# A change to a kernel

A Trainium2 kernel in Tile for eight cores. Each change is traced through the code before it is run; then its result is given, and at the end why.

## The inputs

From the reference program:

~~~python
kernel_name = 'mk_flamingo_gated_d1_seqx_r4_d47246'
~~~

The reference program's inputs, by name, type and shape, before any split over the cores:

~~~text
x: bfloat16 [4, 1024, 256]
ctx_1024: bfloat16 [4, 64, 256]
g_xattn: bfloat16 [1]
g_ffn: bfloat16 [1]
L0_xattn_Wq: bfloat16 [256, 256]
L0_xattn_Wk: bfloat16 [256, 256]
L0_xattn_Wv: bfloat16 [256, 256]
L0_xattn_gru_wih: bfloat16 [768, 256]
L0_xattn_gru_whh: bfloat16 [768, 256]
L0_xattn_gru_bih: bfloat16 [768]
L0_xattn_gru_bhh: bfloat16 [768]
L0_xattn_slot_norm_w: bfloat16 [256]
L0_xattn_input_norm_w: bfloat16 [256]
L0_ffn_gate_w: bfloat16 [16, 256]
L0_ffn_up_w: bfloat16 [16, 1024, 256]
L0_ffn_up_b: bfloat16 [16, 1024]
L0_ffn_gw: bfloat16 [16, 1024, 256]
L0_ffn_gb: bfloat16 [16, 1024]
L0_ffn_down_w: bfloat16 [16, 256, 1024]
L0_ffn_down_b: bfloat16 [16, 256]
L0_ffn_sh_gate_w: bfloat16 [512, 256]
L0_ffn_sh_up_w: bfloat16 [512, 256]
L0_ffn_sh_down_w: bfloat16 [256, 512]
~~~

## The kernel

This version passes the check below. Parts that the changes do not touch are left out, as marked.

~~~python
import math
import concourse.bass as bass
import concourse.tile as tile
from concourse import mybir
from concourse.libnrt import PhysicalAddress, get_dma_mask_from_physical, logical_to_physical_core_id
BF = mybir.dt.bfloat16
F16 = mybir.dt.float16
F32 = mybir.dt.float32
U32 = mybir.dt.uint32
ALU = mybir.AluOpType
ACT = mybir.ActivationFunctionType
AX = mybir.AxisListType
ET = mybir.EngineType
RG = [list(range(8))]
CORES = ("core_a", "core_b", "hbm")
EDGES = (-16.02, -6.0, -3.0, -1.5, -0.5, 0.0, 0.4, 0.7, 0.9, 1.1, 1.3, 1.5, 1.8, 2.2, 3.0, 5.0, 9.0, 16.02)
ROUNDS = 5
CAP = 96
def input_shard_spec():
    return {
        "x": (None, CORES, None),
        "L0_ffn_up_w": (CORES, None, None),
        "L0_ffn_up_b": (CORES, None),
        "L0_ffn_gw": (CORES, None, None),
        "L0_ffn_gb": (CORES, None),
        "L0_ffn_down_w": (CORES, None, None),
        "L0_ffn_down_b": (CORES, None),
    }
def kernel(tc, ins, outs):
    nc = tc.nc
    hd = nc.dram_tensor("hd_rows", [4096, 256], F16)
    dd = [nc.dram_tensor(f"dd_rows{e}", [4096, 256], BF) for e in range(3)]
    with tc.sbuf_pool(name="cst", bufs=1) as P, tc.sbuf_pool(name="wk", bufs=2) as W, \
            tc.psum_pool(name="ps", bufs=1) as PS:
        with tc.manual_schedule(engines={ET.PE, ET.Activation, ET.DVE, ET.Pool, ET.SP}):
            body(tc, nc, ins, outs[0], hd, dd, P, W, PS)
def body(tc, nc, ins, out, hd, dd, P, W, PS):
    V, A, G, T, S = nc.vector, nc.scalar, nc.gpsimd, nc.tensor, nc.sync
    BUFS = {"r": 2, "z": 2, "hn": 2, "m": 1, "wt": 1}
    def ps(tag, shape, dt=F32):
        return PS.tile(shape, dt, tag=tag, name=f"ps_{tag}", bufs=BUFS[tag])
    def after(d, target, why):
        tc.add_manual_dep(d.ins, target.ins.name, mybir.DependencyInfo(
            mybir.DependencyClass.Sync, mybir.DependencyReason.DATA), reason=why)
    def rowsplit(ap):
        return ap.rearrange("(c p) f -> p c f", p=128)
    ctx_sb = P.tile([128, 2, 256], BF, name="ctx_sb")
    S.dma_start(out=ctx_sb[:], in_=ins["ctx_1024"][:, :, :].rearrange("(i j) m f -> (j m) i f", i=2))
    x_sb = P.tile([128, 4, 256], BF, name="x_sb")
    for i in range(2):
        S.dma_start(out=x_sb[:, 2 * i:2 * i + 2, :], in_=ins["x"][2 * i:2 * i + 2, :, :].rearrange("b p f -> p b f"))
    wk_sb = P.tile([128, 2, 256], BF, name="wk_sb")
    A.dma_start(out=wk_sb[:], in_=rowsplit(ins["L0_xattn_Wk"][:, :]))
    wq_sb = P.tile([128, 2, 256], BF, name="wq_sb")
    A.dma_start(out=wq_sb[:], in_=rowsplit(ins["L0_xattn_Wq"][:, :]))
    wih_sb = P.tile([128, 6, 256], BF, name="wih_sb")
    whh_sb = P.tile([128, 6, 256], BF, name="whh_sb")
    wv_sb = P.tile([128, 2, 256], BF, name="wv_sb")
    rows = P.tile([4, 128], BF, name="rows")
    rowsb = P.tile([12, 128], BF, name="rowsb")
# ... lines 61 to 67 left out
    bhn_row = P.tile([1, 256], BF, name="bhn_row")
    S.dma_start(out=bhn_row[:], in_=ins["L0_xattn_gru_bhh"][512:768].rearrange("(o f) -> o f", o=1))
    g_row = P.tile([1, 2], BF, name="g_row")
    S.dma_start(out=g_row[0:1, 0:1], in_=ins["g_xattn"][:].rearrange("(o f) -> o f", o=1))
    S.dma_start(out=g_row[0:1, 1:2], in_=ins["g_ffn"][:].rearrange("(o f) -> o f", o=1))
    gate_sb = P.tile([16, 256], BF, name="gate_sb")
    S.dma_start(out=gate_sb[:], in_=ins["L0_ffn_gate_w"][:, :])
    shg_sb = P.tile([128, 4, 256], BF, name="shg_sb")
    shu_sb = P.tile([128, 4, 256], BF, name="shu_sb")
    shd_sb = P.tile([128, 2, 512], BF, name="shd_sb")
    S.dma_start(out=shg_sb[:], in_=rowsplit(ins["L0_ffn_sh_gate_w"][:, :]))
    S.dma_start(out=shu_sb[:], in_=rowsplit(ins["L0_ffn_sh_up_w"][:, :]))
    rows2 = P.tile([32, 128], BF, name="rows2")
    db_row = P.tile([128, 2, 256], BF, name="db_row")
    raww = P.tile([128, 2, 2, 8, 256], BF, name="raww", tag="big0")
    upw, gww = raww[:, 0], raww[:, 1]
    dww = P.tile([128, 2, 2, 1024], BF, name="dww", tag="big2")
    wbf = P.tile([128, 512], BF, name="wbf")
    V.memset(wbf[:], 0.0)
    ones32 = P.tile([128, 128], F32, name="ones32")
    G.memset(ones32[:], 1.0)
    id32 = P.tile([128, 128], F32, name="id32")
    G.affine_select(out=id32[:], in_=ones32[:], compare_op=ALU.is_equal, fill=0.0, base=0,
                    pattern=[[-1, 128]], channel_multiplier=1)
    mhalf = P.tile([128, 8], F32, name="mhalf")
    G.memset(mhalf[:], -0.5)
    tiny = P.tile([128, 2], F32, name="tiny")
    V.memset(tiny[:], 0.0)
    A.activation(tiny[:, 0:1], tiny[:, 1:2], ACT.Tanh)
    onesc = P.tile([128, 1], F16, name="onesc")
    V.memset(onesc[:], 1.0)
    onesf = P.tile([128, 128], F16, name="onesf")
    G.memset(onesf[:], 1.0)
    onesbf = P.tile([128, 128], BF, name="onesbf")
    V.memset(onesbf[:], 1.0)
    idbf = P.tile([128, 128], BF, name="idbf")
    V.tensor_copy(idbf[:], id32[:])
    id16 = P.tile([128, 128], F16, name="id16")
    V.tensor_copy(id16[:], id32[:])
    idh16 = P.tile([128, 128], F16, name="idh16")
    V.tensor_scalar(idh16[:], id32[:], 0.5, None, op0=ALU.mult)
    ones1 = P.tile([1, 512], BF, name="ones1")
    V.memset(ones1[:], 1.0)
    def keep_warm(n, tag="wt"):
        p = ps(tag, [128, 512])
        for _ in range(n):
            T.matmul(p[:], lhsT=wbf[:, 0:128], rhs=wbf[:], start=True, stop=True)
    keep_warm(7)
    junk = P.tile([128, 256], BF, name="junk")
    cs = P.tile([128, 2], F32, name="cs")
    for i in range(2):
        V.scalar_tensor_tensor(junk[:], ctx_sb[:, i, :], 1.0, ctx_sb[:, i, :], op0=ALU.mult, op1=ALU.mult, accum_out=cs[:, i:i + 1])
    vc = P.tile([128, 2], F32, name="vc")
    V.tensor_scalar(vc[:], cs[:], 1.0 / 256, 1e-6, op0=ALU.mult, op1=ALU.add)
    cr = P.tile([128, 2], F32, name="cr")
    G.tensor_tensor(cr[:], vc[:], mhalf[:, 0:2], op=ALU.pow)
    st6 = P.tile([128, 4, 6], F32, name="st6")
    mv = P.tile([128, 4, 2], F32, name="mv")
# ... lines 126 to 129 left out
    vx5t = P.tile([128, 4], F32, name="vx5")
    vx5 = vx5t[:]
    V.tensor_scalar(vx5, mv[:, :, 1], 1e-5, None, op0=ALU.add)
    rstdt = P.tile([128, 4], F32, name="rstd")
    rstd = rstdt[:]
    G.tensor_tensor(rstd, vx5, mhalf[:, 0:4], op=ALU.pow)
    wihT = P.tile([128, 2, 768], BF, name="wihT")
    whhT = P.tile([128, 2, 768], BF, name="whhT")
    def gruT(src, c, tag):
        p = ps(tag, [128, 6, 128], BF)
        for q in range(6):
            T.transpose(p[:, q, :], src[:, q, 128 * c:128 * (c + 1)], idbf[:])
        return p[:].rearrange("p q f -> p (q f)")
    pn = P.tile([128, 2, 256], F16, name="pn")
    for i in range(2):
        A.activation(pn[:, i, :], ctx_sb[:, i, :], ACT.Identity, scale=cr[:, i:i + 1])
    gq = P.tile([128, 2, 256], F16, name="gq")
    for c in range(2):
# ... lines 148 to 151 left out
    cols = P.tile([128, 16], F32, name="cols")
    wslot16 = P.tile([128, 2], F32, name="wslot16")
# ... lines 154 to 159 left out
    A.copy(cols[:, 0:4], pr[:])
    A.activation(wslot16[:], cols[:, 0:2], ACT.Copy, scale=0.0625)
    pnT = P.tile([128, 2, 256], F16, name="pnT")
    for c in range(2):
        A.activation(pnT[:, c, :], pp[c][:], ACT.Identity, scale=cols[:, 2 + c:3 + c])
    pwv = ps("wt", [128, 2, 256], BF)
    for c in range(2):
        for q in range(2):
            T.transpose(pwv[:, c, 128 * q:128 * (q + 1)], wv_sb[:, q, 128 * c:128 * (c + 1)], idbf[:])
    wvT = P.tile([128, 2, 256], BF, name="wvT")
    A.copy(wvT[:].rearrange("p c f -> p (c f)"), pwv[:].rearrange("p c f -> p (c f)"))
    at = P.tile([128, 2, 256], F16, name="at")
    for c in range(2):
        p = ps("z", [128, 256])
        for j in range(2):
            T.matmul(p[:], lhsT=gq[:, j, 128 * c:128 * (c + 1)], rhs=pnT[:, j, :], start=j == 0, stop=j == 1)
        A.activation(at[:, c, :], p[:], ACT.Identity, scale=wslot16[:, c:c + 1])
    s0 = P.tile([128, 4, 256], F16, name="s0")
    for b in range(4):
        V.tensor_scalar(s0[:, b, :], x_sb[:, b, :], mv[:, b, 0:1], rstd[:, b:b + 1], op0=ALU.subtract, op1=ALU.mult)
    ms0 = P.tile([128, 4], F32, name="ms0")
# ... lines 181 to 183 left out
    rs = W.tile([128, 4], F32, name="rs")
    G.tensor_tensor(rs[:], ms0[:], mhalf[:, 0:4], op=ALU.pow)
    sl0 = P.tile([128, 2, 512], F16, name="sl0")
    p0 = [ps("r", [128, 2, 256], F16) for q in range(2)]
    for b in range(2):
        for c in range(2):
            T.transpose(p0[0][:, c, 128 * b:128 * (b + 1)], s0[:, b, 128 * c:128 * (c + 1)], id16[:])
    pwih = [gruT(wih_sb, 0, "hn")]
    for b in range(2):
        for c in range(2):
            T.transpose(p0[1][:, c, 128 * b:128 * (b + 1)], s0[:, 2 + b, 128 * c:128 * (c + 1)], id16[:])
    VT = P.tile([128, 2, 256], F16, name="VT")
# ... lines 196 to 203 left out
    xT = P.tile([128, 2, 512], BF, name="xT")
    sl = sl0
    brz = P.tile([128, 4], F32, name="brz")
    tg = P.tile([128, 2], F32, name="tg")
    zh = P.tile([128, 2, 2], F16, name="zh")
    G.memset(zh[:], 0.0)
    eps4 = P.tile([1, 4], F32, name="eps4")
    G.memset(eps4[:], 1024e-6)
    ablk = P.tile([128, 2, 2, 128], F16, name="ablk")
    G.memset(ablk[:], 0.0)
    vp = P.tile([128, 2, 768], F16, name="vp")
    def zero_piece(k):
        e, i = k // 4, k % 4
        return S.dma_start(out=dd[e][1024 * i:1024 * (i + 1), :].rearrange("(p k a) f -> p k (a f)", p=128, k=4),
                           in_=wbf[:].unsqueeze(1).to_broadcast([128, 4, 512]))
    shgT = P.tile([128, 2, 512], BF, name="shgT")
    shuT = P.tile([128, 2, 512], BF, name="shuT")
    shdT = P.tile([128, 4, 256], BF, name="shdT")
    ugT = P.tile([128, 2, 2, 2, 1024], BF, name="ugT", tag="big3")
    upT, gwT = ugT[:, 0], ugT[:, 1]
    dwT = P.tile([128, 2, 8, 256], BF, name="dwT")
# ... lines 225 to 256 left out
    def values(i):
        for n0, n1 in ((0, 512), (512, 768)):
            p = ps("r" if n0 == 0 else "z", [128, 512])
            for j in range(2):
                T.matmul(p[:, 0:n1 - n0], lhsT=VT[:, j, 128 * i:128 * (i + 1)], rhs=wihT[:, j, n0:n1], start=j == 0, stop=j == 1)
            (V.tensor_copy if i == 0 else A.copy)(vp[:, i, n0:n1], p[:, 0:n1 - n0])
    gw18 = P.tile([128, 2, 18], BF, name="gw18")
    gsq = P.tile([128, 2, 16], BF, name="gsq")
    ax = P.tile([128, 4, 18], F32, name="ax")
    wsum = P.tile([128, 16], F32, name="wsum")
    nrm = P.tile([128, 16], F32, name="nrm")
    lsend = P.tile([128, 8, 10], F32, name="lsend")
    def gate_weights():
        pgt = ps("wt", [128, 2, 16], BF)
        for c in range(2):
            T.transpose(pgt[:, c, :], gate_sb[:, 128 * c:128 * (c + 1)], idbf[0:16, 0:16])
        G.memset(gw18[:, :, 16:18], 1.0 / 256)
        V.tensor_copy(gw18[:, :, 0:16], pgt[:])
        V.scalar_tensor_tensor(gsq[:], gw18[:, :, 0:16], 1.01, gw18[:, :, 0:16], op0=ALU.mult, op1=ALU.mult)
    nsq = P.tile([128, 18], F32, name="nsq")
# ... lines 277 to 290 left out
    def gate_norms():
        phalf = P.tile([128, 16], F32, name="phalf")
        G.memset(phalf[:], 0.5)
        G.tensor_tensor(nrm[:], nsq[:, 0:16], phalf[:], op=ALU.pow)
        G.tensor_copy(lsend[:, :, 8:10], nrm[:].rearrange("p (s e) -> p s e", e=2))
    def fill(name, tag="wt", eng=A.copy):
        return filler(name, tag, eng)
    sq = None
    rc = {}
    for it in range(3):
        pm = ps("m", [128, 512])
        psc = pm[:, 0:256].rearrange("p (b m) -> p b m", b=4)
        if it > 0:
# ... lines 304 to 307 left out
            ms = W.tile([128, 4], F32, name="ms")
            V.tensor_scalar(ms[:], pm[:, 256:260], 1.0 / 256, 1e-6, op0=ALU.mult, op1=ALU.add)
            rs = W.tile([128, 4], F32, name="rs")
# ... lines 311 to 314 left out
        def hid(tag, f0, c, bias):
            p = ps(tag, [128, 512])
            for j in range(2):
                T.matmul(p[:], lhsT=whhT[:, j, f0 + 128 * c:f0 + 128 * (c + 1)], rhs=sl[:, j, :], start=j == 0, stop=j == 1 and not bias)
            if bias:
                T.matmul(p[:], lhsT=bhn_row[0:1, 128 * c:128 * (c + 1)], rhs=ones1[:], start=False, stop=True)
            return p
        if it == 0:
            pwih.append(gruT(wih_sb, 1, "hn"))
            prb = ps("wt", [128, 12], BF)
            T.transpose(prb[:], rowsb[:], idbf[0:12, 0:12])
        else:
            if it == 1:
                gate_sums()
            else:
                routing_consts_a(rc, P, V, id32)
            gr = [hid("r", 0, 0, False)]
            if it == 1:
                keep_warm(2)
        sc = W.tile([128, 4, 64], F32, name="sc")
        pt = []
        for i in range(2):
            V.tensor_mul(sc[:, 2 * i:2 * i + 2], psc[:, 2 * i:2 * i + 2], rs[:, 2 * i:2 * i + 2].unsqueeze(2).to_broadcast([128, 2, 64]))
        if it == 0:
            V.tensor_copy(wihT[:, 1, :], pwih[1])
# ... lines 340 to 343 left out
        st = W.tile([128, 4], F32, name="st")
        ex = W.tile([128, 2, 128], F16, name="ex")
# ... lines 346 to 349 left out
        ev = W.tile([128, 8, 4], F32, name="ev")
# ... lines 351 to 354 left out
        stb = W.tile([128, 2], F32, name="stb")
        V.tensor_scalar(stb[:], st[:, 0:2], -10.0 * math.log(2.0), None, op0=ALU.add)
        if it == 0:
            pwhh = [gruT(whh_sb, c, "hn") for c in range(2)]
            A.copy(whhT[:, 0, :], pwhh[0])
            V.tensor_copy(whhT[:, 1, :], pwhh[1])
# ... lines 361 to 365 left out
            V.tensor_scalar(brz[:], brz[:], 0.5, None, op0=ALU.mult)
            gr = [hid("r", 0, c, False) for c in range(2)]
            gn, gz = [], []
        else:
            if it == 1:
                routing_consts_pool(rc, P, G, ones32)
                gate_norms()
            else:
                routing_consts_b(rc, P, V, id32)
            gr.append(hid("r", 0, 1, False))
            fill(("u", 0, 0) if it == 1 else ("d", 0, 1), "wt", V.tensor_copy)()
            gn = [hid("hn", 512, 0, True)]
        pu_ = ps("m", [128, 512])
        T.matmul(pu_[:, 0:4], lhsT=ones32[0:1, :], rhs=eps4[:], start=True, stop=False, skip_group_check=True)
        xe = W.tile([128, 2, 8], F32, name="xe")
        for i in range(2):
            cmb = A.activation(xe[:, i, :], ev[:, :, i], ACT.Exp, bias=stb[:, i:i + 1], scale=-1.0)
        zs = W.tile([128, 2, 8], F32, name="zs")
        zt = W.tile([128, 2], F32, name="zt")
# ... lines 385 to 389 left out
        for i in range(2):
            T.matmul(pu_[:, 2 * i:2 * i + 2], lhsT=ex[:, i, :], rhs=zh[:, i, :], start=False, stop=True, skip_group_check=True)
        ri = W.tile([128, 4], F16, name="ri")
        with nc.allow_low_precision(reason="fp16 normaliser feeds an fp16 matmul"):
            V.reciprocal(ri[:], pu_[:, 0:4])
        zi = W.tile([128, 2], F32, name="zi")
        V.reciprocal(zi[:], zt[:])
        rb = W.tile([128, 4, 64], F16, name="rb")
        V.tensor_copy(rb[:], ri[:].unsqueeze(2).to_broadcast([128, 4, 64]))
        e2 = W.tile([128, 2, 128], F16, name="e2")
        for i in range(2):
            V.tensor_scalar(e2[:, i, :], ex[:, i, :], zi[:, i:i + 1], None, op0=ALU.mult)
        gn.append(hid("hn", 512, 0 if it == 0 else 1, True))
        pR = pu_[:, 256:512].rearrange("p (i t) -> p i t", i=2)
        for i in range(2):
            T.matmul(pR[:, i, :], lhsT=rb[:, 2 * i:2 * i + 2, :].rearrange("p j m -> p (j m)"), rhs=id16[:], start=True, stop=True)
        if it == 0:
            gn.append(hid("hn", 512, 1, True))
        else:
            gz = [hid("z", 256, c, False) for c in range(2)]
        for j in range(2):
            V.tensor_mul(ablk[64 * j:64 * (j + 1), :, j, :], e2[64 * j:64 * (j + 1)], pR[64 * j:64 * (j + 1)])
        if it == 2:
            routing_consts_c(rc, P, V, id32)
        def gx(p, f0, first):
            for i in range(2):
                T.matmul(p[:, 256 * i:256 * (i + 1)], lhsT=vp[:, i, f0:f0 + 128], rhs=ablk[:, i].rearrange("p j t -> p (j t)"),
                         start=first and i == 0, stop=True, skip_group_check=True)
        loads = []
        if it == 0:
# ... lines 420 to 424 left out
            loads.append(S.dma_start(out=rows2[16:32, :], in_=ins["L0_ffn_gb"][:, :].rearrange("e (c p) -> (e c) p", p=128)))
            loads.append(S.dma_start(out=db_row[:], in_=ins["L0_ffn_down_b"][:, :].unsqueeze(0).to_broadcast([128, 2, 256])))
            loads.append(zero_piece(0))
        elif it == 1:
# ... lines 429 to 438 left out
        def act(name, p, func, bias, scale):
            t = W.tile([128, 512], F16, name=name, bufs=1)
            A.activation(t[:], p[:], func, bias=bias, scale=scale)
            return t
        for c in range(2):
            gx(gr[c], 128 * c, False)
        if it == 0:
            gz = [hid("z", 256, c, False) for c in range(2)]
        for c in range(2):
            gx(gz[c], 256 + 128 * c, False)
        tr = [act(f"tr{c}", gr[c], ACT.Tanh, brz[:, c:c + 1], 0.5) for c in range(2)]
        px_, u = [], []
# ... lines 451 to 456 left out
        for c in range(2):
            t = W.tile([128, 512], F16, name=f"u{c}", bufs=1)
            V.scalar_tensor_tensor(t[:], tr[c][:], 1.0, gn[c][:], op0=ALU.add, op1=ALU.mult)
            T.matmul(px_[c][:], lhsT=idh16[:], rhs=t[:], start=False, stop=True, skip_group_check=True)
        evs = [fill(win[0], "wt"), fill(win[1], "hn"), fill(win[2], "hn")]
        n_, zq, wq_ = [], [], []
        for c in range(2):
            tz = act(f"tz{c}", gz[c], ACT.Tanh, brz[:, 2 + c:3 + c], 0.5)
            n_.append(act(f"n{c}", px_[c], ACT.Tanh, cols[:, 8 + c:9 + c], 1.0))
            wc = W.tile([128, 512], F16, name=f"wc{c}", bufs=1)
# ... lines 467 to 469 left out
        nsl = W.tile([128, 2, 512], F16, name="sl")
# ... lines 471 to 473 left out
        sq = W.tile([128, 2, 512], F16, name="sq", bufs=1)
        if it == 2:
            xs = W.tile([128, 2, 512], F16, name="xs", bufs=1)
        zcs = [W.tile([128, 512], F16, name=f"zc{c}", bufs=1) for c in range(2)]
# ... lines 478 to 499 left out
        if it == 1:
            mx2 = P.tile([128, 4], F32, name="mx2")
            V.tensor_scalar(mx2[:], mv[:, :, 0], 2.0, None, op0=ALU.mult)
            tgc = P.tile([128, 3], F32, name="tgc")
# ... lines 504 to 520 left out
    v1 = P.tile([128, 4], F32, name="v1")
    V.scalar_tensor_tensor(v1[:], pq[:, :, 16], tg[:, 0:1], mx2[:], op0=ALU.mult, op1=ALU.add)
    v3 = P.tile([128, 4], F32, name="v3")
    V.scalar_tensor_tensor(v3[:], pss[:, 0, :], tgc[:, 2:3], vx5, op0=ALU.mult, op1=ALU.add)
    v2 = P.tile([128, 4], F32, name="v2")
    V.scalar_tensor_tensor(v2[:], v1[:], tgc[:, 0:1], pq[:, :, 16], op0=ALU.mult, op1=ALU.mult)
    v4 = P.tile([128, 4], F32, name="v4")
    V.scalar_tensor_tensor(v4[:], pss[:, 1, :], tgc[:, 1:2], v3[:], op0=ALU.mult, op1=ALU.add)
    v5 = P.tile([128, 4], F32, name="v5")
    V.tensor_add(v5[:], v4[:], v2[:])
    v6 = P.tile([128, 4], F32, name="v6")
    G.tensor_scalar(v6[:], v5[:], 1e-5, None, op0=ALU.max)
    r1 = P.tile([128, 4], F32, name="r1")
    G.tensor_tensor(r1[:], v6[:], mhalf[:, 0:4], op=ALU.pow)
    rl = P.tile([128, 4, 17], F32, name="rl")
    V.scalar_tensor_tensor(rl[:], pq[:, :, 0:17], tg[:, 0:1], ax[:, :, 0:17], op0=ALU.mult, op1=ALU.add)
    mw = P.tile([128, 4, 16], F32, name="mw")
    V.tensor_mul(mw[:], rl[:, :, 16:17].to_broadcast([128, 4, 16]), wsum[:].unsqueeze(1).to_broadcast([128, 4, 16]))
    V.tensor_sub(mw[:], rl[:, :, 0:16], mw[:])
    x1 = P.tile([128, 4, 256], F32, name="x1")
    def x1_rows(b):
        V.scalar_tensor_tensor(x1[:, b, :], pf[b // 2][:, b % 2, :], tg[:, 0:1], x_sb[:, b, :], op0=ALU.mult, op1=ALU.add)
    x1_rows(0)
    V.tensor_mul(lsend[:, :, 0:8].rearrange("p s (b e) -> p s b e", e=2),
                 mw[:].rearrange("p b (s e) -> p s b e", e=2),
                 r1[:].unsqueeze(1).unsqueeze(3).to_broadcast([128, 8, 4, 2]))
    L = P.tile([128, 8, 10], F32, name="L")
    with tc.collective(replica_groups=RG, shared_outs=[L[:]], sems=1) as cc:
        (sem,) = cc.sems
        inc = cc.remote_dma_broadcast_einops(L[:], lsend[:], remote_sem=sem, rearrange="R p S f -> S p R f")
        cc.wait_inc(sem, inc, acquire=[L[:]])
    nm1 = P.tile([128, 4], F32, name="nm1")
    V.scalar_tensor_tensor(nm1[:], rl[:, :, 16], -1.0, r1[:], op0=ALU.mult, op1=ALU.mult)
    h16 = P.tile([128, 4, 256], F16, name="h16")
    for b in range(1, 4):
        x1_rows(b)
    for b in range(4):
        if b < 2:
            A.activation(h16[:, b, :], x1[:, b, :], ACT.Identity, bias=nm1[:, b:b + 1], scale=r1[:, b:b + 1])
        else:
            G.tensor_scalar(h16[:, b, :], x1[:, b, :], r1[:, b:b + 1], nm1[:, b:b + 1], op0=ALU.mult, op1=ALU.add)
    plr = [ps("z", [128, 2, 128]) for _ in range(2)]
    lx = P.tile([128, 4, 8, 2, 8], F32, name="lx")
    for b in range(4):
        (V.tensor_copy if b % 2 == 0 else A.copy)(lx[:, b], L[:, :, 2 * b:2 * b + 2].unsqueeze(3).to_broadcast([128, 8, 2, 8]))
        T.transpose(plr[b // 2][:, b % 2, :], lx[:, b].rearrange("p r e j -> p (r e j)"), id32[:])
    keep_warm(6)
    lrt = P.tile([128, 512], F32, name="lrt")
    lr = lrt[:]
    A.copy(lrt[:, 0:256], plr[0][:].rearrange("p b t -> p (b t)"))
    pidx, it512, it32, scst, ustr, c17, crow, one32, _ = rc["pool"]
    jm2, em32, jm4 = rc["a"]
    j1, j0 = rc["b"]
    edw, k17, emat, esel = rc["c"]
    nj = P.tile([128, 2], F32, name="nj")
    nP = P.tile([128, 1], F32, name="nP")
    V.scalar_tensor_tensor(nj[:], em32[:], 1.0, L[:, 0, 8:10], op0=ALU.mult, op1=ALU.mult, accum_out=nP[:])
    t2 = W.tile([128, 2], F32, name="t2")
    V.tensor_scalar(t2[:], j0[:], nP[:, 0:1], None, op0=ALU.mult)
    edn = P.tile([128, 2, 17], F32, name="edn")
    V.tensor_scalar(edn[:], edw[:], nP[:, 0:1], None, op0=ALU.mult)
    V.tensor_copy(lrt[:, 256:512], plr[1][:].rearrange("p b t -> p (b t)"))
    scr = P.tile([128, 512], F16, name="scr")
    scrA = P.tile([128, 512], BF, name="scrA")
    hT16 = P.tile([128, 2, 512], F16, name="hT16")
    acs = P.tile([128, 4, 512], BF, name="acs")
    pend = []
    with tc.collective(replica_groups=RG, shared_outs=[hd[:, :]], sems=1) as cc:
        (sem,) = cc.sems
        inc = cc.remote_dma_broadcast_einops(hd[:, :].rearrange("(R b p) f -> p R b f", R=8, b=4), h16[:], remote_sem=sem, repeat="R p b f -> S p R b f")
        cc.wait_inc(sem, inc, acquire=[hd[:, :]])
    def hT_mm():
        pT = ps("hn", [128, 2, 512], F16)
        for c in range(2):
            for b in range(4):
                T.transpose(pT[:, c, 128 * b:128 * (b + 1)], h16[:, b, 128 * c:128 * (c + 1)], id16[:])
        def rest():
            A.copy(hT16[:].rearrange("p c f -> p (c f)"), pT[:].rearrange("p c f -> p (c f)"))
        return rest
    def shared_mm(f):
        pgg, pu = ps("z", [128, 512]), ps("hn", [128, 512])
        for j in range(2):
            T.matmul(pgg[:], lhsT=shgT[:, j, 128 * f:128 * (f + 1)], rhs=hT16[:, j, :], start=j == 0, stop=j == 1)
        for j in range(2):
            T.matmul(pu[:], lhsT=shuT[:, j, 128 * f:128 * (f + 1)], rhs=hT16[:, j, :], start=j == 0, stop=j == 1)
        def rest():
            sg_ = W.tile([128, 512], F16, name="silu")
            A.activation(sg_[:], pgg[:], ACT.Silu)
            if f == 3:
                V.tensor_mul(acs[:, f, :], pu[:], sg_[:])
                return
            su_ = W.tile([128, 512], F16, name="shup")
            A.copy(su_[:], pu[:])
            G.tensor_mul(acs[:, f, :], su_[:], sg_[:])
        return rest
    els = P.tile([128, 4], F32, name="els")
    Lv = L[:, :, 0:8].rearrange("p r (b e) -> p e r b", e=2)
    vals = P.tile([128, 2, 65], F16, name="vals")
    nvals = P.tile([128, 2, 65], F16, name="nvals")
    cnt = [P.tile([128, 2], F32, name=f"cnt{r % 2}") if r < 2 else None for r in range(2)]
    stp = P.tile([128, ROUNDS, 2], F32, name="stp")
    jt2 = P.tile([128, ROUNDS, 2], F32, name="jt2")
    lo0 = P.tile([128, 2], F32, name="lo0")
    wd0 = P.tile([128, 1], F32, name="wd0")
    junk2 = P.tile([128, 2, 17], F32, name="junk2")
    lo = None
    for r in range(ROUNDS):
        ct = cnt[r % 2]
        A.activation(scrA[:], lr, ACT.Sign, bias=t2[:, 1:2], accum_out=ct[:, 1:2])
        V.tensor_scalar(scr[:], lr, t2[:, 0:1], None, op0=ALU.is_ge, op1=ALU.add, accum_out=ct[:, 0:1])
        for rest in pend:
            rest()
        pend = []
        if r == ROUNDS - 1:
            nl = W.tile([128, 1], F32, name="nlast")
            V.scalar_tensor_tensor(nl[:], stp[:, r - 1, 0:1], kk[:, 0:1], lo[:, 0:1], op0=ALU.mult, op1=ALU.add)
            V.tensor_scalar(els[:, 2:4], esel[:], nl[:, 0:1], None, op0=ALU.mult)
            pls = ps("hn", [128, 4])
            T.matmul(pls[:], lhsT=ones32[:], rhs=els[:], start=True, stop=True)
            pc = ps("m", [128, 2, 16])
            for e in range(2):
                T.matmul(pc[:, e, :], lhsT=ones1[0:1, 0:128], rhs=crow[:], start=e == 0, stop=False, skip_group_check=True)
            c32 = W.tile([128, 2, 2, 8], F16, name="c32")
            V.tensor_mul(c32[:], jm4[:], ct[:].unsqueeze(1).unsqueeze(3).to_broadcast([128, 2, 2, 8]))
            T.matmul(pc[:].rearrange("p e q -> p (e q)"), lhsT=onesf[:], rhs=c32[:].rearrange("p e k j -> p (e k j)"),
                     start=False, stop=True, skip_group_check=True)
            evf = fill(("g", 1, 1), "wt")
            elb = P.tile([128, 4], F32, name="elb")
            V.tensor_copy(elb[:], pls[:])
            k32 = W.tile([128, 2, 16], F32, name="k32")
            kk2 = W.tile([128, 2], F32, name="kk2")
            for e in range(2):
                V.tensor_scalar(k32[:, e], pc[:, e], 511.5, None, op0=ALU.is_ge, op1=ALU.add, accum_out=kk2[:, e:e + 1])
            thr2 = P.tile([128, 2], F32, name="thr2")
            V.tensor_mul(thr2[:], kk2[:], elb[:, 0:2])
            V.tensor_add(thr2[:], thr2[:], elb[:, 2:4])
            break
        pc = ps("m", [128, 16])
        T.matmul(pc[:], lhsT=ones1[0:1, 0:128], rhs=crow[:], start=True, stop=False)
        c16 = W.tile([128, 16], F16, name="c16")
        V.tensor_mul(c16[:].rearrange("p (k j) -> p k j", k=2), jm2[:], ct[:].unsqueeze(2).to_broadcast([128, 2, 8]))
        T.matmul(pc[:], lhsT=emat[:].rearrange("p r e j -> p (r e j)"), rhs=c16[:], start=False, stop=True)
        if r == 0:
            pend.append(hT_mm())
        elif r < 4:
            pend.append(shared_mm(r - 1))
        if r != 2:
            keep_warm(2)
        if r == 1:
            G.tensor_scalar(stp[:, :, 0], c17[:], wd0[:, 0:1], None, op0=ALU.mult)
            G.tensor_scalar(stp[:, :, 1], stp[:, :, 0], -1.0, None, op0=ALU.mult)
            G.tensor_scalar(jt2[:, :, 0], stp[:, :, 0], j1[:, 0:1], None, op0=ALU.mult)
            G.tensor_scalar(jt2[:, :, 1], stp[:, :, 1], j1[:, 3:4], None, op0=ALU.mult)
            G.tensor_scalar(els[:, 0:2], esel[:], stp[:, ROUNDS - 1, 0:1], None, op0=ALU.mult)
        elif r > 1:
            nl = W.tile([128, 2], F32, name="nl")
            V.scalar_tensor_tensor(nl[:], stp[:, r - 1, :], kk[:, 0:1], lo[:], op0=ALU.mult, op1=ALU.add)
            lo = nl
        if 0 < r < ROUNDS - 1:
            l2 = W.tile([128, 2], F32, name="l2")
            V.tensor_add(l2[:], lo[:], jt2[:, r + 1, :])
        if r == 0:
            V.tensor_scalar(k17[:, 0:16], pc[:], 511.5, None, op0=ALU.is_ge)
            for k, acc in ((0, lo0[:, 0:1]), (1, wd0[:])):
                V.scalar_tensor_tensor(junk2[:, k, :], k17[:], 1.0, edn[:, k, :], op0=ALU.mult, op1=ALU.mult, accum_out=acc)
            V.tensor_scalar(lo0[:, 1:2], lo0[:, 0:1], -1.0, None, op0=ALU.mult)
            lo = lo0
            t2 = W.tile([128, 2], F32, name="t2")
            V.scalar_tensor_tensor(t2[:], j1[:, 1:3], wd0[:, 0:1], lo0[:], op0=ALU.mult, op1=ALU.add)
            continue
        k16 = W.tile([128, 16], F32, name="k16")
        kk = W.tile([128, 1], F32, name="kk")
        V.tensor_scalar(k16[:], pc[:], 511.5, None, op0=ALU.is_ge, op1=ALU.add, accum_out=kk[:])
        if r < ROUNDS - 1:
            t2 = W.tile([128, 2], F32, name="t2")
            V.scalar_tensor_tensor(t2[:], stp[:, r, :], kk[:, 0:1], l2[:], op0=ALU.mult, op1=ALU.add)
        if r == ROUNDS - 2:
            V.tensor_copy(vals[:, :, 32:64].rearrange("p e (r b) -> p e r b", r=8), Lv)
            V.tensor_copy(vals[:, :, 64], pidx[:].to_broadcast([128, 2]))
    evf()
    msk = P.tile([128, 2, 32], F16, name="msk")
    V.tensor_tensor(msk[:].rearrange("p e (r b) -> p e r b", r=8), Lv, thr2[:].unsqueeze(2).unsqueeze(3).to_broadcast([128, 2, 8, 4]), op=ALU.is_ge)
    pos = P.tile([128, 2, 32], F16, name="pos")
    pb = []
    V.tensor_tensor_scan(pos[:].rearrange("p e t -> p (e t)"), one32[:], msk[:].rearrange("p e t -> p (e t)"), 0.0, op0=ALU.mult, op1=ALU.add)
    for e in range(2):
        p = ps("m" if e == 0 else "hn", [128, 2])
        for k in range(2):
            T.matmul(p[:, k:k + 1], lhsT=ustr[:, k, :], rhs=pos[:, e, 31:32], start=True, stop=True)
        pb.append(p)
    idx, scor, xg = [], [], []
    pvs = []
    for e in range(2):
        gb_ = W.tile([128, 512], F16, name="geb")
        ge_ = W.tile([128, 512], F16, name="gee")
        V.tensor_scalar(vals[:, e, 0:32], pos[:, e, :], pb[e][:, 0:1], None, op0=ALU.add)
        V.tensor_scalar(gb_[:], it512[:], pb[e][:, 0:1], None, op0=ALU.is_ge)
        A.activation(nvals[:, e, :], vals[:, e, :], ACT.Copy, scale=-1.0)
        V.tensor_scalar(ge_[:], it512[:], pb[e][:, 1:2], None, op0=ALU.is_ge)
        if e == 0:
            evf = fill(("d", 1, 0), "hn")
        pv = ps("r" if e == 0 else "z", [128, 4, 65])
        for s in range(4):
            T.matmul(pv[:, s, :], lhsT=gb_[:, 128 * s:128 * (s + 1)], rhs=vals[:, e, :], start=True, stop=False)
            T.matmul(pv[:, s, :], lhsT=ge_[:, 128 * s:128 * (s + 1)], rhs=nvals[:, e, :], start=False, stop=True)
        if e == 1:
            keep_warm(3, "hn")
        cm = W.tile([128, 4, 32], F32, name="cm")
        V.tensor_tensor(cm[:], pv[:, :, 0:32], scst[:].unsqueeze(2).to_broadcast([128, 4, 32]), op=ALU.is_le)
        tt = P.tile([128, 4], F32, name=f"tt{e}")
        V.tensor_reduce(tt[:], cm[:], axis=AX.X, op=ALU.add)
        ix = P.tile([128, 4], U32, name=f"ix{e}")
        V.scalar_tensor_tensor(ix[:], tt[:], 128.0, pv[:, :, 64], op0=ALU.mult, op1=ALU.add)
        idx.append(ix)
        pvs.append((pv, tt))
        g = P.tile([128, 4, 256], F16, name=f"xg{e}")
        for s in range(4):
            G.indirect_dma_start(out=g[:, s, :], out_offset=None, in_=hd[:, :],
                                 in_offset=bass.IndirectOffsetOnAxis(ap=ix[:, s:s + 1], axis=0))
        xg.append(g)
        if e == 1:
            posv = pos[:, 1, :].rearrange("p (r b) -> p r b", r=8)
            e8 = P.tile([128, 8], F16, name="e8")
            V.memset(e8[:], 0.0)
            V.tensor_copy(e8[:, 1:8], posv[:, 0:7, 3])
            d8 = P.tile([128, 8], F16, name="d8")
            V.tensor_sub(d8[:], posv[:, :, 3], e8[:])
            pb8 = ps("hn", [128, 16])
            T.matmul(pb8[:, 0:8], lhsT=ustr[:, 0, :], rhs=d8[:], start=True, stop=True)
            T.matmul(pb8[:, 8:16], lhsT=onesf[:], rhs=d8[:], start=True, stop=True)
        evf()
        if e == 0:
            evf = shared_mm(3)
    evf = fill(("d", 1, 1), "wt")
    pr2 = ps("m", [128, 32], BF)
    T.transpose(pr2[:], rows2[:], idbf[0:32, 0:32])
    cols2 = P.tile([128, 32], F32, name="cols2")
    A.copy(cols2[:], pr2[:])
    cb32 = rc["cb"]
    cqs = []
    csend = P.tile([128, 8, 2], F32, name="csend")
    def one_hot(e):
        cq = P.tile([128, 4, 32], F32, name=f"cq{e}")
        V.tensor_tensor(cq[:], it32[:].unsqueeze(1).to_broadcast([128, 4, 32]), pvs[e][1][:].unsqueeze(2).to_broadcast([128, 4, 32]), op=ALU.is_equal)
        cqs.append(cq)
    def scores(e):
        cw = W.tile([128, 4, 32], F32, name="cw")
        V.tensor_mul(cw[:], cqs[e][:], pvs[e][0][:, :, 32:64])
        sl_ = P.tile([128, 4], F32, name=f"sl_{e}")
        V.tensor_reduce(sl_[:], cw[:], axis=AX.X, op=ALU.add)
        sc_ = P.tile([128, 4], F32, name=f"sc_{e}")
        A.activation(sc_[:], sl_[:], ACT.Tanh, scale=0.5)
        scor.append(sc_)
    b8 = P.tile([128, 8], F32, name="b8")
    V.scalar_tensor_tensor(b8[:], pb8[:, 0:8], -1.0, e8[:], op0=ALU.add, op1=ALU.subtract)
    rk16 = P.tile([128, 2, 32], F16, name="rk16")
    V.tensor_add(rk16[:, 0, :].rearrange("p (r b) -> p r b", r=8), posv, b8[:].unsqueeze(2).to_broadcast([128, 8, 4]))
    V.tensor_scalar(rk16[:, 1, :], rk16[:, 0, :], -1.0, None, op0=ALU.mult)
    prk = ps("r", [128, 4, 32])
    for q in range(4):
        T.matmul(prk[:, q, :], lhsT=gb_[:, 128 * q:128 * (q + 1)], rhs=rk16[:, 0, :], start=True, stop=False)
        T.matmul(prk[:, q, :], lhsT=ge_[:, 128 * q:128 * (q + 1)], rhs=rk16[:, 1, :], start=False, stop=True)
    mx8 = P.tile([128, 1], F32, name="mx8")
    V.tensor_reduce(mx8[:], pb8[:, 8:16], axis=AX.X, op=ALU.max)
    V.tensor_scalar(csend[:, :, 1], mx8[:].to_broadcast([128, 8]), CAP + 0.5, None, op0=ALU.is_ge)
    rk = P.tile([128, 4], F32, name="rk")
    tok1 = P.tile([128, 4, 32], F32, name="tok1")
    ixf = P.tile([128, 4], F32, name="ixf")
    def ranks():
        cw = W.tile([128, 4, 32], F32, name="cw")
        V.tensor_mul(cw[:], cqs[1][:], prk[:])
        V.tensor_reduce(rk[:], cw[:], axis=AX.X, op=ALU.add)
    def tokens():
        V.tensor_tensor(tok1[:], cb32[:].rearrange("p r b -> p (r b)").unsqueeze(1).to_broadcast([128, 4, 32]),
                        pvs[1][0][:, :, 64:65].to_broadcast([128, 4, 32]), op=ALU.add)
        V.scalar_tensor_tensor(ixf[:], pvs[1][1][:], 128.0, pvs[1][0][:, :, 64], op0=ALU.mult, op1=ALU.add)
    own8 = P.tile([128, 4, 8], F16, name="own8")
    rowc = P.tile([128, 4], U32, name="rowc")
    orank = P.tile([128, 4, 128], F16, name="orank")
    crv = P.tile([128, 8, 2], F32, name="crv")
    late = P.tile([128, 8, 768], BF, name="late", tag="big2")
    oh, p1t = late[:, :, 0:512], late[:, :, 512:768]
    flag = []
    def slot_codes_a():
        G.tensor_mul(tok1[:], tok1[:], cqs[1][:])
        with nc.allow_low_precision(reason="integers up to 512"):
            V.tensor_reduce(own8[:], tok1[:].rearrange("p s (r b) -> p s r b", r=8), axis=AX.X, op=ALU.add)
        for q in range(4):
            G.tensor_scalar(orank[:, q, :], it512[:, 0:128], rk[:, q:q + 1], None, op0=ALU.is_equal)
    def slot_codes_b():
        pcd = ps("m", [128, 8])
        for q in range(4):
            T.matmul(pcd[:], lhsT=orank[:, q, :], rhs=own8[:, q, :], start=q == 0, stop=q == 3)
        codes = V.tensor_scalar(csend[:, :, 0], pcd[:], -1.0, None, op0=ALU.add)
        cd = P.tile([128, 4], F32, name="cd")
        V.tensor_reduce(cd[:], own8[:], axis=AX.X, op=ALU.add)
        V.scalar_tensor_tensor(ixf[:], ixf[:], 1.0, cd[:], op0=ALU.add, op1=ALU.subtract)
        V.tensor_add(rowc[:], ixf[:], rk[:])
        for k in range(8, 12):
            after(zero_piece(k), codes, "when the queues are idle")
        with tc.collective(replica_groups=RG, shared_outs=[crv[:]], sems=1) as cc:
            (sem,) = cc.sems
            inc = cc.remote_dma_broadcast_einops(crv[:], csend[:], remote_sem=sem, rearrange="R p S f -> S p R f")
            cc.wait_inc(sem, inc, acquire=[crv[:]])
        fm = P.tile([128, 4], F32, name="fm")
        G.tensor_tensor(fm[:], crv[:, 0:4, 1], crv[:, 4:8, 1], op=ALU.add)
        G.tensor_tensor(fm[:, 0:2], fm[:, 0:2], fm[:, 2:4], op=ALU.add)
        fi = P.tile([128, 1], U32, name="fi")
        G.tensor_tensor(fm[:, 0:1], fm[:, 0:1], fm[:, 1:2], op=ALU.add)
        G.tensor_scalar(fi[:], fm[:, 0:1], 0.5, None, op0=ALU.is_ge)
        flag.append(nc.values_load(fi[0:1, 0:1], engines=[ET.Pool], min_val=0, max_val=1,
                                   skip_runtime_bounds_check_because="it is the result of a comparison"))
    acb = P.tile([128, 2, 8, 512], BF, name="acb", tag="big1")
    xgT = [P.tile([128, 2, 512], F16, name=f"xgT{e}") for e in range(2)]
    def gathered(e, h, tag):
        px = ps(tag, [128, 2, 256], F16)
        for s in range(2):
            for c in range(2):
                T.transpose(px[:, c, 128 * s:128 * (s + 1)], xg[e][:, 2 * h + s, 128 * c:128 * (c + 1)], id16[:])
        A.copy(xgT[e][:, :, 256 * h:256 * (h + 1)], px[:])
    def chunk(e, f, t0=0, n=512, tags=("r", "z")):
        pu, pgg = ps(tags[0], [128, 512]), ps(tags[1], [128, 512])
        for j in range(2):
            T.matmul(pgg[:, 0:n], lhsT=gwT[:, e, j, 128 * f:128 * (f + 1)], rhs=xgT[e][:, j, t0:t0 + n], start=j == 0, stop=j == 1)
        for j in range(2):
            T.matmul(pu[:, 0:n], lhsT=upT[:, e, j, 128 * f:128 * (f + 1)], rhs=xgT[e][:, j, t0:t0 + n], start=j == 0, stop=j == 1)
        sg_ = W.tile([128, 512], F16, name="silu")
        A.activation(sg_[:, 0:n], pgg[:, 0:n], ACT.Silu, bias=cols2[:, 16 + 8 * e + f:17 + 8 * e + f])
        V.scalar_tensor_tensor(acb[:, e, f, t0:t0 + n], pu[:, 0:n], cols2[:, 8 * e + f:8 * e + f + 1], sg_[:, 0:n], op0=ALU.add, op1=ALU.mult)
    sep = P.tile([128, 8], F32, name="sep")
    def down(e):
        scat = []
        for s in range(4):
            p = ps("hn", [128, 256])
            dbs = W.tile([128, 256], F16, name="dbs")
            V.tensor_scalar(dbs[:], db_row[:, e, :], scor[e][:, s:s + 1], None, op0=ALU.mult)
# ... lines 857 to 867 left out
    def fence(scat):
        w = G.memset(sep[:, 4:5], 0.0)
        for d in scat:
            after(w, d, "all rows are in place before they are sent")
    ysb = [P.tile([128, 4, 256], BF, name=f"ysb{e}") for e in range(2)]
    p0t = P.tile([128, 8, 4, 256], BF, name="part0", tag="big0")
    p2t = P.tile([128, 8, 4, 256], BF, name="part2", tag="big3")
    one_hot(0)
    gathered(0, 0, "m")
    keep_warm(2, "hn")
    scores(0)
    evf()
# ... lines 880 to 883 left out
    for h in range(2):
        for f in range(8):
            chunk(0, f, 256 * h, 256, ("r", "z") if f % 2 == 0 else ("hn", "wt"))
            if h == 0 and f == 3:
                gathered(0, 1, "m")
# ... lines 889 to 896 left out
    def token_one_hots(x):
        V.tensor_scalar(oh[:, x, :], it512[:], crv[:, x, 0:1], None, op0=ALU.is_equal)
    for f in range(2):
        chunk(1, f)
        token_one_hots(f)
    fence(down(0))
    fin = P.tile([128, 4, 256], BF, name="fin")
# ... lines 904 to 914 left out
    def more_rows(cc, sem):
        ov = P.tile([128, 4], F32, name="ov")
        G.tensor_scalar(ov[:], rk[:], CAP - 0.5, None, op0=ALU.is_ge)
        G.tensor_mul(ysb[1][:], ysb[1][:], ov[:].unsqueeze(2).to_broadcast([128, 4, 256]))
        for q in range(4):
            G.indirect_dma_start(out=dd[2][:, :], out_offset=bass.IndirectOffsetOnAxis(ap=idx[1][:, q:q + 1], axis=0),
# ... lines 921 to 929 left out
    for b in range(4):
        for f in range(4):
            T.matmul(sums[b][:], lhsT=acs[:, f, 128 * b:128 * (b + 1)], rhs=shdT[:, f, :], start=f == 0, stop=False)
    for b in range(4):
        V.tensor_add(p0t[:, 0:4, b, :], p0t[:, 0:4, b, :], p0t[:, 4:8, b, :])
        for r in range(4):
            T.matmul(sums[b][:], lhsT=idbf[:], rhs=p0t[:, r, b, :], start=False, stop=False)
    keep_warm(3)
    got = P.tile([128, 8, 1], F32, name="got")
    with tc.collective(replica_groups=RG, shared_outs=[p1t, p2t[:], acb[:], got[:]], sems=7) as cc:
# ... lines 940 to 948 left out
        def combine(b):
            for r in range(8):
                T.matmul(sums[b][:], lhsT=oh[0:CAP, r, 128 * b:128 * (b + 1)], rhs=p1t[0:CAP, r, :], start=False, stop=r == 7)
            return V.scalar_tensor_tensor(fin[:, b, :], sums[b][:], tg[:, 1:2], x1[:, b, :], op0=ALU.mult, op1=ALU.add)
        for b in range(4):
# ... lines 954 to 966 left out
def routing_consts_pool(rc, P, G, ones32):
    pidx = P.tile([128, 1], F32, name="pidx")
    G.iota(pidx[:], pattern=[[0, 1]], base=0, channel_multiplier=1, allow_small_or_imprecise_dtypes=True)
    it512 = P.tile([128, 512], F16, name="it512")
    G.iota(it512[:], pattern=[[1, 512]], base=0, channel_multiplier=0, allow_small_or_imprecise_dtypes=True)
    it32 = P.tile([128, 32], F32, name="it32")
    G.iota(it32[:], pattern=[[1, 32]], base=0, channel_multiplier=0, allow_small_or_imprecise_dtypes=True)
    scst = P.tile([128, 4], F32, name="scst")
    G.iota(scst[:], pattern=[[128, 4]], base=0, channel_multiplier=1, allow_small_or_imprecise_dtypes=True)
    ustr = P.tile([128, 2, 128], F16, name="ustr")
    for k, op in ((0, ALU.is_gt), (1, ALU.is_ge)):
        G.affine_select(out=ustr[:, k, :], in_=ones32[:], compare_op=op, fill=0.0, base=0, pattern=[[1, 128]], channel_multiplier=-1)
    c17 = P.tile([128, ROUNDS], F32, name="c17")
    for r in range(ROUNDS):
        G.memset(c17[:, r:r + 1], 17.0 ** -r)
    crow = P.tile([1, 16], BF, name="crow")
    G.memset(crow[0:1, 0:8], 0.0)
    G.memset(crow[0:1, 8:16], 2048.0)
    one32 = P.tile([128, 64], F16, name="one32")
    G.memset(one32[:], 1.0)
    G.memset(one32[:, 32:33], 0.0)
    edt = P.tile([128, 18], F32, name="edt")
    for k, v in enumerate(EDGES):
        G.memset(edt[:, k:k + 1], v)
    cb32 = P.tile([128, 8, 4], F32, name="cb32")
    G.iota(cb32[:], pattern=[[0, 8], [128, 4]], base=1, channel_multiplier=0, allow_small_or_imprecise_dtypes=True)
    rc["cb"] = cb32
    rc["pool"] = pidx, it512, it32, scst, ustr, c17, crow, one32, edt
def routing_consts_a(rc, P, V, id32):
    jm2 = P.tile([128, 2, 8], F32, name="jm2")
    jm32, jmh = jm2[:, 0], jm2[:, 1]
    V.tensor_reduce(jm32, id32[:].rearrange("p (q j) -> p j q", j=8), axis=AX.X, op=ALU.add)
    V.tensor_scalar(jmh, jm32, 0.5, None, op0=ALU.mult)
    em32 = P.tile([128, 2], F32, name="em32")
    V.tensor_reduce(em32[:], id32[:].rearrange("p (r e j) -> p e r j", e=2, j=8), axis=AX.XY, op=ALU.add)
    jm4 = P.tile([128, 2, 2, 8], F32, name="jm4")
    for e in range(2):
        V.tensor_scalar(jm4[:, e], jm2[:], em32[:, e:e + 1], None, op0=ALU.mult)
    rc["a"] = jm2, em32, jm4
def routing_consts_b(rc, P, V, id32):
# ... lines 1007 to 1010 left out
    j1 = P.tile([128, 4], F32, name="j1")
    jt = P.tile([128, 3, 8], F32, name="jt")
# ... lines 1013 to 1015 left out
    jr = P.tile([128, 3], F32, name="jr")
# ... lines 1017 to 1021 left out
    j0 = P.tile([128, 2], F32, name="j0")
# ... lines 1023 to 1025 left out
def routing_consts_c(rc, P, V, id32):
    em32 = rc["a"][1]
    edt = rc["pool"][8]
    edw = P.tile([128, 2, 17], F32, name="edw")
# ... lines 1030 to 1033 left out
    k17 = P.tile([128, 17], F32, name="k17")
    V.memset(k17[:, 16:17], 1.0)
    emat = P.tile([128, 8, 2, 8], F16, name="emat")
    V.tensor_copy(emat[:], em32[:].unsqueeze(1).unsqueeze(3).to_broadcast([128, 8, 2, 8]))
    esel = P.tile([128, 2], F32, name="esel")
    V.tensor_copy(esel[:, 0:1], id32[:, 0:1])
    V.tensor_copy(esel[:, 1:2], id32[:, 8:9])
    rc["c"] = edw, k17, emat, esel
~~~

## The check

Each version is built for the chip and then run in the instruction-level simulator with its race detector on. The run must end, and the outputs must be finite and agree with the reference within bounds. A version can fail by a data race, a semaphore race, a deadlock, NaN or inf, wrong values, a read of memory that it has not written, or a refusal by the build. The simulator fills memory that was never written with NaN and refuses most reads of bytes that still belong to an earlier tile. Tile gives a tile its slot at its first write; tiles of one tag take their slots in the order in which the code first writes them, while other ready work may be reordered; a deadlock over slots is found when the kernel is built.

## Change 1, to the kernel above

~~~diff
--- before.py
+++ after.py
@@ -616,7 +616,6 @@
     els = P.tile([128, 4], F32, name="els")
     Lv = L[:, :, 0:8].rearrange("p r (b e) -> p e r b", e=2)
     vals = P.tile([128, 2, 65], F16, name="vals")
-    nvals = P.tile([128, 2, 65], F16, name="nvals")
     cnt = [P.tile([128, 2], F32, name=f"cnt{r % 2}") if r < 2 else None for r in range(2)]
     stp = P.tile([128, ROUNDS, 2], F32, name="stp")
     jt2 = P.tile([128, ROUNDS, 2], F32, name="jt2")
@@ -632,19 +631,19 @@
             rest()
         pend = []
         if r == ROUNDS - 1:
-            nl = W.tile([128, 1], F32, name="nlast")
-            V.scalar_tensor_tensor(nl[:], stp[:, r - 1, 0:1], kk[:, 0:1], lo[:, 0:1], op0=ALU.mult, op1=ALU.add)
-            V.tensor_scalar(els[:, 2:4], esel[:], nl[:, 0:1], None, op0=ALU.mult)
-            pls = ps("hn", [128, 4])
-            T.matmul(pls[:], lhsT=ones32[:], rhs=els[:], start=True, stop=True)
+            V.tensor_scalar(els[:, 2:4], esel[:], nlast[:, 0:1], None, op0=ALU.mult)
             pc = ps("m", [128, 2, 16])
             for e in range(2):
                 T.matmul(pc[:, e, :], lhsT=ones1[0:1, 0:128], rhs=crow[:], start=e == 0, stop=False, skip_group_check=True)
+            pls = ps("r", [128, 4])
+            T.matmul(pls[:], lhsT=ones32[:], rhs=els[:], start=True, stop=True)
             c32 = W.tile([128, 2, 2, 8], F16, name="c32")
             V.tensor_mul(c32[:], jm4[:], ct[:].unsqueeze(1).unsqueeze(3).to_broadcast([128, 2, 2, 8]))
             T.matmul(pc[:].rearrange("p e q -> p (e q)"), lhsT=onesf[:], rhs=c32[:].rearrange("p e k j -> p (e k j)"),
                      start=False, stop=True, skip_group_check=True)
             evf = fill(("g", 1, 1), "wt")
+            V.tensor_copy(vals[:, :, 32:64].rearrange("p e (r b) -> p e r b", r=8), Lv)
+            V.tensor_copy(vals[:, :, 64], pidx[:].to_broadcast([128, 2]))
             elb = P.tile([128, 4], F32, name="elb")
             V.tensor_copy(elb[:], pls[:])
             k32 = W.tile([128, 2, 16], F32, name="k32")
@@ -664,7 +663,7 @@
             pend.append(hT_mm())
         elif r < 4:
             pend.append(shared_mm(r - 1))
-        if r != 2:
+        if r not in (1, 2):
             keep_warm(2)
         if r == 1:
             G.tensor_scalar(stp[:, :, 0], c17[:], wd0[:, 0:1], None, op0=ALU.mult)
@@ -695,8 +694,8 @@
             t2 = W.tile([128, 2], F32, name="t2")
             V.scalar_tensor_tensor(t2[:], stp[:, r, :], kk[:, 0:1], l2[:], op0=ALU.mult, op1=ALU.add)
         if r == ROUNDS - 2:
-            V.tensor_copy(vals[:, :, 32:64].rearrange("p e (r b) -> p e r b", r=8), Lv)
-            V.tensor_copy(vals[:, :, 64], pidx[:].to_broadcast([128, 2]))
+            nlast = P.tile([128, 1], F32, name="nlast")
+            V.scalar_tensor_tensor(nlast[:], stp[:, r, 0:1], kk[:, 0:1], lo[:, 0:1], op0=ALU.mult, op1=ALU.add)
     evf()
     msk = P.tile([128, 2, 32], F16, name="msk")
     V.tensor_tensor(msk[:].rearrange("p e (r b) -> p e r b", r=8), Lv, thr2[:].unsqueeze(2).unsqueeze(3).to_broadcast([128, 2, 8, 4]), op=ALU.is_ge)
@@ -715,14 +714,13 @@
         ge_ = W.tile([128, 512], F16, name="gee")
         V.tensor_scalar(vals[:, e, 0:32], pos[:, e, :], pb[e][:, 0:1], None, op0=ALU.add)
         V.tensor_scalar(gb_[:], it512[:], pb[e][:, 0:1], None, op0=ALU.is_ge)
-        A.activation(nvals[:, e, :], vals[:, e, :], ACT.Copy, scale=-1.0)
-        V.tensor_scalar(ge_[:], it512[:], pb[e][:, 1:2], None, op0=ALU.is_ge)
+        V.tensor_scalar(ge_[:], it512[:], pb[e][:, 1:2], -1.0, op0=ALU.is_ge, op1=ALU.mult)
         if e == 0:
             evf = fill(("d", 1, 0), "hn")
         pv = ps("r" if e == 0 else "z", [128, 4, 65])
         for s in range(4):
             T.matmul(pv[:, s, :], lhsT=gb_[:, 128 * s:128 * (s + 1)], rhs=vals[:, e, :], start=True, stop=False)
-            T.matmul(pv[:, s, :], lhsT=ge_[:, 128 * s:128 * (s + 1)], rhs=nvals[:, e, :], start=False, stop=True)
+            T.matmul(pv[:, s, :], lhsT=ge_[:, 128 * s:128 * (s + 1)], rhs=vals[:, e, :], start=False, stop=True)
         if e == 1:
             keep_warm(3, "hn")
         cm = W.tile([128, 4, 32], F32, name="cm")
~~~

### Trace

1. The diff, hunk by hunk.
 - Hunk 1 removes the SBUF tile `nvals`, [128, 2, 65] F16.
 - Hunk 2, round r = 4: drops the `nl`/"nlast" computation and reads `nlast` instead; moves `pls` from PSUM tag "hn" to tag "r", issued after the two `crow` matmuls; adds the two `vals` copies there.
 - Hunk 3: `keep_warm(2)` now also skips r = 1.
 - Hunk 4, round r = 3: the `vals` copies leave and `nlast` (pool P, [128, 1]) is computed.
 - Hunk 5: the `nvals` activation goes; `ge_` becomes `is_ge` then multiply by -1.0; the second `pv` matmul takes `vals`.

2. Is `nlast` the same number as before? Old, at r = 4: `stp[:, r - 1, 0:1]` is `stp[:, 3]`, `kk` is from round 3, and `lo` is round 3's `nl`. New, at r = 3: `stp[:, r, 0:1]` is `stp[:, 3]`. `kk` is rebound a few lines earlier in the same trip, by `V.tensor_scalar(k16[:], pc[:], 511.5, ...)`. `lo = nl` was set under `elif r > 1`. All three operands match. The branch `r == ROUNDS - 2` runs at r = 3 only, before the r = 4 trip reads the name, so the name is bound and the bytes written.

3. Does `els` still hold everything when `pls` reads it? `els[:, 0:2]` is written by Pool at r = 1 from `stp[:, 4, 0:1]`; `els[:, 2:4]` is written by VectorE just before. The matmul follows both and Tile orders them. `elb` copies `pls` afterwards. The contents of `thr2` stay the same.

4. Can tag "r" hold `pls` without a cycle? BUFS gives "r" two slots. Within the rounds `shared_mm` uses "z" and "hn", `hT_mm` uses "hn", and the round counts use "m". After `pls`, the next printed "r" users are `pv` for e = 0 and then `prk`. `pls` is released by `V.tensor_copy(elb[:], pls[:])`, which waits for nothing later. `pv[0]` lives until `scores(0)`, which follows `prk` in the code; `prk` therefore needs the slot that `pls` had, and `elb` has freed it. The two live tiles at that point are `pv[0]` and `prk`, as many as there are slots. `chunk` then takes "r", after `scores(0)` and `ranks()` can run without it. No cycle appears on the printed lines.

5. Does moving `pls` break accumulation? `pc` is in tag "m", with `start=e == 0` first and later matmuls without start; `pls` opens its own group in a different tile, and two live tiles do not share a bank. The clear stays inside the bank of the output, as the Trainium skill's PSUM page states for `first_mm`. The `pc` bits survive.

6. Are the `vals` columns written before use? Both copies now come on VectorE at r = 4, after which the e loop writes `vals[:, e, 0:32]` and TensorE reads `vals[:, e, :]`, 65 columns. 32 + 32 + 1 = 65, so every column has a writer. `pidx` and `Lv` exist well before. No later printed line names `nvals`.

7. Does removing `keep_warm(2)` at r = 1 lose a wait or a value? Its "wt" tile holds products of the zeroed `wbf` and has no reader. Nothing goes with it.

8. Is the new `ge_` legal, and does `pv` keep its value? `V.tensor_scalar(ge_[:], it512[:], pb[e][:, 1:2], -1.0, op0=ALU.is_ge, op1=ALU.mult)` has an SBUF input, one PSUM pointer scalar and an immediate; it yields 0 or -1 in F16. Old product: ge · (-vals). New: (-ge) · vals. These are exactly equal, so `pv`, `tt`, `ix` and the gathers are unchanged.

9. Who else reads `ge_`? After the loop, `ge_` names the tile of e = 1. The rank block reads it: `T.matmul(prk[:, q, :], lhsT=ge_[:, 128 * q:128 * (q + 1)], rhs=rk16[:, 1, :], start=False, stop=True)`. Its operand is still `V.tensor_scalar(rk16[:, 1, :], rk16[:, 0, :], -1.0, None, op0=ALU.mult)`. No hunk touches either line. Is the sign applied twice?
 - Old: gb · rk - ge · rk. `gb_` marks slots at or above partition p's exclusive prefix, `ge_` at or above the inclusive one, so the difference selects the single partition that holds the slot.
 - New: gb · rk + (-ge) · (-rk) = gb · rk + ge · rk, summed over every partition at or before the holder, most of them counted twice.

 Numbers: suppose 512 selected tokens spread evenly, 4 per partition and 64 per source core. `rk16` in a column then grows like p/2. For a slot held by partition 64 the true rank is about 32; the new sum is about 2 · (0 + ... + 63)/2, near 2000. For partition 127 it is near 8000. Only slots at the very start can come out right.

10. Where do these ranks go? `ranks()` picks the column through `cqs[1]` and reduces to `rk`. `orank` compares `it512[:, 0:128]` with `rk`: ranks past 127 match nothing, and others hit the wrong row. `pcd` then sums zeros or misplaced `own8` codes; `csend[:, :, 0]` becomes -1 or a wrong code. After the exchange, `oh` is built by `is_equal` with `crv[:, x, 0:1]`; -1 matches no token, so `combine` drops most of expert 1's rows from `sums[b]`. The values remain finite. The fallback flag rests on `mx8`, from `pb8`, which is unaffected, so it does not rescue these rows.

11. `V.tensor_add(rowc[:], ixf[:], rk[:])` formed 512 · R + rank, at most 4095. With ranks in the thousands it passes 4095, for example 3584 + 2000. Its reader is not printed (`down` is partly left out), so whether an out-of-range row stops the run earlier cannot be settled here.

12. Weighing: steps 2 to 8 close. Step 9 is certain on every schedule, since it is arithmetic rather than order: the sign of `ge_` was flipped for `pv` while the second user kept its own negation. The printed path leads to finite but wrong contributions of expert 1. An out-of-bounds row index through `rowc` is the rival outcome. The forecast is wrong values.

Verdict before the run: it gives wrong values (chance of passing: 3 in 100).

### Result

The version read memory that it had not written, or went out of bounds.

~~~text
concourse.bass_interp.WorkerFailure: Worker process crashed during simulation: 1 (exit code 1), 4 (exit code 1), 7 (exit code 1)
Worker 1 raised ValueError: Out of bounds access - some indices were bigger than the bounds check: 4095. The first is 4202 as a uint32, in I-1848.
(The other workers' errors are in this exception's `raised`, and on stderr.)
~~~

## Trying a fix

Step 9 found this fault and step 11 its route through `rowc`, the likely index in I-1848. Index 4202 exceeds 4095 because `ge_` and `rk16[:, 1, :]` both carry the minus. One must go; dropping the one in `rk16` keeps the change's negated `ge_`.

~~~diff
--- before.py
+++ after.py
@@ -774,9 +774,8 @@
     rk16 = P.tile([128, 2, 32], F16, name="rk16")
     V.tensor_add(rk16[:, 0, :].rearrange("p (r b) -> p r b", r=8), posv, b8[:].unsqueeze(2).to_broadcast([128, 8, 4]))
-    V.tensor_scalar(rk16[:, 1, :], rk16[:, 0, :], -1.0, None, op0=ALU.mult)
     prk = ps("r", [128, 4, 32])
     for q in range(4):
         T.matmul(prk[:, q, :], lhsT=gb_[:, 128 * q:128 * (q + 1)], rhs=rk16[:, 0, :], start=True, stop=False)
-        T.matmul(prk[:, q, :], lhsT=ge_[:, 128 * q:128 * (q + 1)], rhs=rk16[:, 1, :], start=False, stop=True)
+        T.matmul(prk[:, q, :], lhsT=ge_[:, 128 * q:128 * (q + 1)], rhs=rk16[:, 0, :], start=False, stop=True)
     mx8 = P.tile([128, 1], F32, name="mx8")
     V.tensor_reduce(mx8[:], pb8[:, 8:16], axis=AX.X, op=ALU.max)
~~~

With `ge_` at 0 or -1 and `rk16[:, 0, :]` in both matmuls, `prk` is again the holder's rank, so `rowc` stays within 4095. The second plane of `rk16` is neither written nor read, and no tile or slot is added. The remaining risk is a fault that the early stop hid. Chance of passing: 94 in 100.

The patched version passed the check.

The run confirms that with one sign removed the index stays in bounds and the outputs agree; the patched version was not run on a chip. It cures the fault and keeps all of change 1, giving up no overlap that the code shows. That `rowc` held the reported index is a guess at a left-out line. The other place to mend is `ge_`: restoring its positive form, which would bring `nvals` back. `rk16` keeps an unused second plane. Moving `pls` and dropping `keep_warm(2)` were tested only together with the rest.

## Why change 1 failed

The rule is that a difference of two masks needs exactly one minus, in the mask or in the operand, for every pair of matmuls that shares the mask. It comes from the arithmetic of the code; the stop comes from the simulator's bounds check. Before the change, `ge_` was 0 or 1 and both of its users negated their own operand, which kept the ranks true. A chip would compute the same false ranks, so its results would be harmed.

The trace in hindsight. Step 9 found the cause, and its sums recount: about 2016 for partition 64 before its own 32 is added, about 8000 for partition 127. Step 11 carried the error to `V.tensor_add(rowc[:], ixf[:], rk[:])` and past the limit, but left the outcome open because the reader is not printed, and step 12 ranked wrong values first.

What step 11 left unweighed is whether `rowc` is used as an index. The printed code points that way: `rowc = P.tile([128, 4], U32, name="rowc")` has the dtype of `ix`, which feeds `IndirectOffsetOnAxis`; `more_rows` scatters into `dd[2]`; and `dd` is declared `[4096, 256]`. A row number beyond the last row therefore had one likely use, an indirect access that stops the run, while wrong values are judged only after a run ends. By the trace's own even spread, late slots of core 7 pass the limit by thousands.

Steps 2, 4 and 8, on `nlast`, the slots of tag "r" and the product in `pv`, hold against the code and agree with the passing run.

To carry over. When a change moves a sign from one matmul operand to a mask, check every later reader of that mask for a negation it still carries. If the resulting number becomes a row index, compare its range with the buffer's rows, since an out-of-bounds stop comes before any comparison of values.
